# A change to a kernel

A Trainium2 kernel in raw Bass. Each change is traced through the code before it is run; then its result is given, and at the end why.

## The inputs

From the reference program:

~~~python
kernel_name = 'mk_xattn_seq_d2_seqx_r4_1b2e32'
~~~

The reference program's inputs, by name, type and shape:

~~~text
x: float32 [16, 128, 512]
ctx_2048: float32 [16, 128, 512]
mask_BxS2_ik0: int32 [16, 128]
mask_Bx1xSxS2_ff0: float32 [16, 1, 128, 128]
L0_xattn_q_w: float32 [512, 512]
L0_xattn_q_b: float32 [512]
L0_xattn_kv_w: float32 [512, 1024]
L0_xattn_kv_b: float32 [1024]
L0_xattn_out_w: float32 [512, 512]
L0_xattn_out_b: float32 [512]
L0_xattn_postnorm_w: float32 [512]
L0_xattn_mlp_w1: float32 [512, 2048]
L0_xattn_mlp_b1: float32 [2048]
L0_xattn_mlp_w2: float32 [2048, 512]
L0_xattn_mlp_b2: float32 [512]
L1_xattn_Wq: float32 [512, 512]
L1_xattn_bq: float32 [512]
L1_xattn_Wk: float32 [512, 128]
L1_xattn_bk: float32 [128]
L1_xattn_Wv: float32 [512, 128]
L1_xattn_bv: float32 [128]
L1_xattn_Wo: float32 [512, 512]
L1_xattn_bo: float32 [512]
L1_xattn_gamma: float32 [512]
L1_xattn_beta: float32 [512]
~~~

## The kernel

This version passes the check below. Parts that the changes do not touch are left out, as marked.

~~~python
from contextlib import ExitStack
import concourse.bass as bass
from concourse import mybir
F32 = mybir.dt.float32
F32R = mybir.dt.float32r
I32 = mybir.dt.int32
ALU = mybir.AluOpType
ACT = mybir.ActivationFunctionType
AX = mybir.AxisListType
B, R, H = 16, 128, 512
P = 128
KC = H // P
FF = 4 * H
FC = FF // P
EPS = 1e-6
HEADS0, DH0 = 16, 32
HEADS1, KV1, DH1 = 32, 8, 16
GROUPS1 = HEADS1 // KV1
NEWTON = 3
FAR = 3.4028234e38
NEG = -1e30
SB = 4
RC = 2
ROUNDS = KC // RC
HALVES = ("hi", "lo")
PASSES = ((0, 0), (0, 1), (1, 0))
class Walk:
    def __init__(self, per_step):
        self.per_step, self.n, self.it, self.steps = per_step, dict.fromkeys(per_step, 0), None, 0
    def enter(self, it, steps):
        self.it, self.steps, self.entered = it, steps, dict(self.n)
    def leave(self, iterations):
        for name, per in self.per_step.items():
# ... lines 34 to 36 left out
        self.it = None
    def so_far(self, name, slots=1, slot=0):
        before = (self.n[name] - slot + slots - 1) // slots
# ... lines 40 to 43 left out
    def use(self, name, slots=1):
        slot = self.n[name] % slots
        before = self.so_far(name, slots, slot)
# ... lines 47 to 52 left out
class Staging:
# ... lines 54 to 56 left out
        self.first = [sum(len(part) for part in parts[:n]) for n in range(len(parts) + 1)]
# ... lines 58 to 61 left out
        self.hi = top.enter_context(nc.semaphore("staged_hi"))
        self.split = top.enter_context(nc.semaphore("staged_split"))
# ... lines 64 to 72 left out
    def splits(self, u):
        return sum(unit[2] for unit in self.units[:u])
    def load(self, sp, u):
        before = self.sharing(u)[:-1]
        if before:
            sp.wait_ge(self.split, self.splits(before[-1] + 1))
        for parts, cols, frm in self.units[u][1]:
            to = self.view(u)[parts]
            sp.dma_start(to if cols is None else to[:, :, cols], frm).then_inc(self.loaded[self.slot(u)], 16)
    def prefetched(self, n):
        return range(self.first[n], min(self.first[n] + self.SLOTS, self.first[n + 1]))
    def take_hi(self, nc, act, u, targets):
        act.wait_ge(self.loaded[self.slot(u)], self.loads(u))
        for view, (hi, _) in targets:
            nc.scalar.activation(hi, view(self.view(u)), ACT.Copy).then_inc(self.hi, 1)
    def take_lo(self, nc, dve, u, targets):
        for n, (view, (hi, lo)) in enumerate(targets):
            dve.wait_ge(self.hi, self.splits(u) + n + 1)
            nc.vector.tensor_tensor(lo, view(self.view(u)), hi.bitcast(F32), ALU.subtract)\
                .then_inc(self.split, 1)
def whole(staged):
    return staged
def split_product(nc, out, stationary, moving, chunks, first=True, last=True):
    for k in range(chunks):
        for a, b in PASSES:
            mm = nc.tensor.matmul(out, stationary(a, k), moving(b, k),
                                  start=first and k == 0 and (a, b) == PASSES[0],
                                  stop=last and k == chunks - 1 and (a, b) == PASSES[-1])
    return mm
def xattn_kernel(nc, x, ctx_rows, key_mask, add_mask, q_w0, q_b0, kv_w0, kv_b0, out_w0, out_b0, post_w0,
                 w1, b1, w2, b2, Wq, bq, Wk, bk, Wv, bv, Wo, bo, gamma, beta, out):
    with ExitStack() as top:
        ident = top.enter_context(nc.sbuf_tensor("ident", [P, P], F32))
        kept_n = nc.dram_tensor("kept_n", [B, P, KC, R], F32, kind="Internal").ap()
        kept_y = nc.dram_tensor("kept_y", [B, R, H], F32, kind="Internal").ap()
        kept_c = nc.dram_tensor("kept_c", [B, 2, P, KC, R], F32, kind="Internal").ap()
        kept = (kept_n, kept_y, kept_c)
        n_in = top.enter_context(nc.sbuf_tensor("n_in", [P, KC, 2 * R], F32))
        y_rows = [top.enter_context(nc.sbuf_tensor(f"y_rows{i}", [P, H], F32)) for i in range(2)]
        sems = {name: [top.enter_context(nc.semaphore(f"{name}{i}")) for i in range(2)]
                for name in ("n_stored", "y_stored", "c_stored", "y_loaded")}
        sems["n_loaded"] = top.enter_context(nc.semaphore("n_loaded"))
        handed = (kept, n_in, y_rows, sems)
        S = [top.enter_context(nc.psum_tensor(f"S{j}", [P, 512], F32)) for j in range(SB)]
        J = [top.enter_context(nc.psum_tensor(f"J{j}", [P, 512], F32)) for j in range(2)]
        O = top.enter_context(nc.psum_tensor("O", [P, 512], F32))
        T = top.enter_context(nc.psum_tensor("T", [P, 512], F32))
        banks = (S, J, O, T)
        every = slice(0, P)
        half = [slice(2 * u, 2 * u + 2) for u in range(FC // 2)]
        part0 = [(H, [(every, None, by_chunk(q_w0)[:, half[u]])], 1) for u in range(2)]
        part0 += [(2 * H, [(every, None, by_chunk(kv_w0)[:, k:k + 1])], 2) for k in range(KC)]
        part0 += [(H, [(every, None, by_chunk(out_w0)[:, half[u]])], 1) for u in range(2)]
        part1 = []
        for u in range(FC // 2):
            part1 += [(2 * P, [(every, None, by_chunk(w1)[:, :, u * 2 * P:(u + 1) * 2 * P])], 1),
                      (H, [(every, None, by_chunk(w2)[:, half[u]])], 1)]
        KW1 = KV1 * DH1
        o_rows = Wo.rearrange("(g c d) n -> g d c n", c=GROUPS1, d=DH1)
        part2 = [(H, [(every, None, by_chunk(Wq)[:, half[u]])], 1) for u in range(2)]
        part2 += [(2 * KW1, [(every, slice(0, KW1), by_chunk(Wk)), (every, slice(KW1, 2 * KW1), by_chunk(Wv))], 1)]
        part2 += [(H, [(slice(DH1 * g, DH1 * (g + 1)), None, o_rows[g][:, half[u]]) for g in range(KV1)], 1)
                  for u in range(2)]
        staging = Staging(nc, top, [part0, part1, part2], 6)
# ... lines 137 to 144 stand in the diff
def engine_ops(**own):
    assert set(own) <= set(OPS)
    return dict.fromkeys(OPS, lambda *_: None) | own
def attention(nc, top, staging, L, ident, handed, banks, x, ctx_rows, mask, q_b, kv_b, o_b,
              norm_w, norm_b, out):
    S, J, O, T = banks
    (kept_n, kept_y, kept_c), n_in, y_rows, sems = handed
    st = ExitStack()
    def sb(name, shape, dt=F32):
        return st.enter_context(nc.sbuf_tensor(f"{name}_{L}", shape, dt))
    def sem(name):
        return top.enter_context(nc.semaphore(f"{name}_{L}"))
    keys = 2 * R if L == 0 else R
    per_bank = 512 // keys
    scale = 1.0 / DH0 if L == 0 else float(DH1) ** -0.5
    KW, KW1 = H, KV1 * DH1
    KINDS = (0, 1) if L == 0 else (1,)
    with st:
        wq = [sb(f"wq{h}", [P, KC, H], F32R) for h in HALVES]
        wo = [sb(f"wo{h}", [P, KC, H], F32R) for h in HALVES]
        if L == 0:
            wk = [sb(f"wk{h}", [P, KC, KW], F32R) for h in HALVES]
            wv = [sb(f"wv{h}", [P, KC, KW], F32R) for h in HALVES]
        else:
            wc = [sb(f"wc{h}", [P, KC, 2 * KW1], F32R) for h in HALVES]
        bq_all = sb("bq_all", [P, H])
        bo_all = sb("bo_all", [P, H])
        nw_all = sb("nw_all", [P, H])
# ... lines 173 to 178 left out
            nb_all = sb("nb_all", [P, H])
            bc_all = sb("bc_all", [P, 2 * KW1])
            parity = sb("parity", [P, 2])
            cT = [[sb(f"cT{i}{h}", [P, KC, R], F32R) for h in HALVES] for i in range(2)]
            natural_rows = [{1: y_rows[i][:, :]} for i in range(2)]
        resid = [sb(f"resid{i}", [P, H]) for i in range(2)]
        hT = [sb(f"hT{h}", [P, KC, len(KINDS), R], F32R) for h in HALVES]
        of_kind = {kind: n for n, kind in enumerate(KINDS)}
        Qn = sb("Qn", [P, H])
        QT = [[sb(f"QT{i}{h}", [P, KC, R], F32R) for h in HALVES] for i in range(2)]
# ... lines 189 to 195 left out
            Cn = sb("Cn", [P, KW1])
# ... lines 197 to 199 left out
        pr = [sb(f"pr{i}", [P, SB, 512]) for i in range(2)]
        nmax = [sb(f"nmax{i}", [P, SB * per_bank]) for i in range(2)]
        den = [sb(f"den{i}", [P, SB * per_bank]) for i in range(2)]
        rec = [sb(f"rec{i}", [P, SB * per_bank]) for i in range(2)]
        pT = sb("pT", [P, SB, 512])
        aT = [[sb(f"aT{i}{h}", [P, KC, R], F32R) for h in HALVES] for i in range(1 + L)]
        res = sb("res", [P, H])
        nrm = sb("nrm", [P, H])
        stat = sb("stat", [P, 16])
        if L == 1:
            three_halves = sb("three_halves", [P, 1])
            fin = [sb(f"fin{i}", [P, H]) for i in range(2)]
        consts_loaded, zeroed, prepared = map(sem, ("consts_loaded", "zeroed", "prepared"))
# ... lines 213 to 217 left out
            rows_loaded = sems["y_loaded"]
            c_loaded = [sem(f"c_loaded{i}") for i in range(2)]
            parity_ready, c_hi = sem("parity_ready"), sem("c_hi")
        mask_loaded = [sem(f"mask_loaded{i}") for i in range(2)]
        stored = [sem(f"stored{i}") for i in range(2)]
# ... lines 223 to 229 left out
            sem, ("resid_ready", "madd_ready", "hT_hi", "bank_seen", "p_ready", "rec_ready", "normed",
                  "aT_hi", "q_hi", "k_hi", "summed", "squared", "small", "guess_ready", "newton",
                  "root_ready", "nrm_ready", "scaled", "fin_ready"))
# ... lines 233 to 239 left out
        u0 = staging.first[2 * L]
        targets = {}
# ... lines 242 to 252 left out
        end = staging.first[2 * L + 1]
# ... lines 254 to 304 left out
            def exp(j):
                if behind:
                    do["exp"](b, s, 0, j)
# ... lines 308 to 435 left out
        with nc.Block() as block:
# ... lines 437 to 439 left out
                def load_rows(b, s):
                    if L == 0:
                        sp.dma_start(rows[s][:, 0, :], ctx_rows[b]).then_inc(rows_loaded[s], 16)
                        sp.dma_start(rows[s][:, 1, :], x[b]).then_inc(rows_loaded[s], 16)
                    else:
                        sp.dma_start(y_rows[s][:, :], kept_y[b]).then_inc(rows_loaded[s], 16)
                def load_mask(b, s):
                    if L == 0:
                        sp.dma_start(mrow[s][:, :], mask[b].partition_broadcast(P)).then_inc(mask_loaded[s], 16)
                    else:
                        sp.dma_start(madd[s][:, :], mask[b, 0]).then_inc(mask_loaded[s], 16)
                def load_context(b, s):
                    for h in range(2):
                        sp.dma_start(cT[s][h][:, :, :].bitcast(F32), kept_c[b, h]).then_inc(c_loaded[s], 16)
# ... lines 454 to 478 left out
                def turn(b, s, kind):
                    j, n = w.use("J", 2)
                    if kind == 0:
                        turned[:] = [(J_taken[j], n + 1)]
# ... lines 483 to 485 left out
                        sp.dma_start(kept_c[b, h], hT[h][:, :, 0, :].bitcast(F32)).then_inc(sems["c_stored"][s], 16)
# ... lines 487 to 489 left out
                def store(b, s):
                    sp.wait_ge(*finished[0])
                    sp.dma_start(kept_n[b], n_out[s][:, :, :]).then_inc(sems["n_stored"][s], 16)
# ... lines 493 to 515 left out
                        sp.wait_ge(sems["y_stored"][s], 16 * (B // 2))
                        sp.wait_ge(sems["c_stored"][s], 32 * (B // 2))
# ... lines 518 to 605 left out
                            act.wait_ge(sems["c_stored"][1 - s], m * 32)
# ... lines 607 to 609 left out
                def query(b, s):
                    w.use("J")
# ... lines 612 to 618 left out
                def context(b, s):
                    w.use("J")
                def value(b, s, kind):
                    w.use("J")
                def turn_query(b, s):
                    _, n = w.use("T")
                    act.wait_ge(T_full, n + 1)
                    nc.scalar.activation(QT[s][0][:, :, :], T[:, :].rearrange("p (k r) -> p k r", k=KC),
                                         ACT.Copy, scale=scale).then_inc(q_hi, 1)
# ... lines 628 to 636 left out
                def scores(b, s, r):
                    w.use("S")
# ... lines 639 to 650 left out
                def probs(b, s, r):
                    _, n = w.use("S")
                    for j in range(1, SB, 2):
                        act.wait_ge(S_full[j], n + 1)
                        nc.scalar.activation(pT[:, j, :], S[j][:, :], ACT.Copy).then_inc(S_taken[j], 1)
                def output(b, s):
                    j, n = w.use("J", 2)
                    if L == 0:
                        act.wait_ge(J_taken[j], n + 1)
                        nc.scalar.activation(nrm[:, :], res[:, :], ACT.Square, accum_out=stat[:, 0:1])\
                            .then_inc(squared, 1)
# ... lines 662 to 685 left out
                def turn(b, s, kind):
                    low[kind] = w.use("J", 2)
# ... lines 688 to 710 left out
                        def by_group(t):
                            return t[:, :].rearrange("p (g c d) -> p g c d", c=GROUPS1, d=DH1)
# ... lines 713 to 727 left out
                        def heads(t):
                            return t[:, KW1:2 * KW1].rearrange("p (m a d) -> p a m d", a=2, d=DH1)[:, a]
# ... lines 730 to 755 left out
                def scores(b, s, r):
                    _, scored[r] = w.use("S")
# ... lines 758 to 782 left out
                def probs(b, s, r):
                    _, n = w.use("S")
                    for j in range(0, SB, 2):
                        dve.wait_ge(S_full[j], n + 1)
                        nc.vector.tensor_copy(pT[:, j, :], S[j][:, :]).then_inc(S_taken[j], 1)
# ... lines 788 to 863 left out
            def _(pe):
# ... lines 865 to 915 left out
                def turn_context(b, s):
                    pe.wait_ge(*natural["context"])
                    j, n = w.use("J", 2)
                    natural["turned_context"] = (J_taken[j], n + 1)
                    pe.wait_ge(J_taken[j], n)
                    nc.tensor.transpose(J[j][:, 0:R], Cn[:, :], ident[:, :]).then_inc(J_full[j], 1)
# ... lines 922 to 924 left out
                def scores(b, s, r):
# ... lines 926 to 928 left out
                    for c in range(RC):
                        for qh, kh in PASSES:
                            for j in range(SB):
# ... lines 932 to 936 left out
                                if c == RC - 1 and (qh, kh) == PASSES[-1]:
                                    mm.then_inc(S_full[j], 1)
                turned = {}
                def probs(b, s, r):
# ... lines 941 to 943 left out
                    for j in range(SB):
# ... lines 945 to 950 left out
                        mm.then_inc(S_full[j], 1)
                def values(b, s, r):
                    _, n = w.use("O")
                    pe.wait_ge(O_taken, n)
                    for j in range(SB):
                        pe.wait_ge(S_taken[j], turned[r] + 1)
                    if L == 0:
                        for c in range(RC):
                            for kind in range(2):
                                for j in range(SB):
                                    head = 4 * (RC * r + c) + j
                                    at = (c * 2 + kind) * R
                                    mm = nc.tensor.matmul(O[32 * j:32 * (j + 1), c * R:(c + 1) * R],
                                                          V[s][:, kind, head * DH0:(head + 1) * DH0],
                                                          pT[:, j, at:at + R], start=kind == 0, stop=kind == 1)
                    else:
                        for a in range(2):
                            for j in range(SB):
                                mm = nc.tensor.matmul(O[32 * j:32 * (j + 1), 0:RC * R], V[s][:, j, a, :],
                                                      pT[:, j, a * RC * R:(a + 1) * RC * R],
                                                      start=a == 0, stop=a == 1)
                    mm.then_inc(O_full, 1)
                def output(b, s):
                    pe.wait_ge(O_taken, w.event("done") * ROUNDS)
                    j, n = w.use("J", 2)
                    pe.wait_ge(J_taken[j], n)
                    split_product(nc, J[j][:, :], lambda h, k: aT[s if L else 0][h][:, k, :], lambda h, k: wo[h][:, k, :], KC)\
                        .then_inc(J_full[j], 1)
                def finish(b, s):
                    if L == 0:
                        _, n = w.use("T")
                        pe.wait_ge(T_taken, n)
                        pe.wait_ge(nrm_ready, w.so_far("done"))
                        for k in range(KC):
                            mm = nc.tensor.transpose(T[:, k * R:(k + 1) * R], nrm[:, k * P:(k + 1) * P], ident[:, :])
                        mm.then_inc(T_full, 1)
                all_entries(pe, w, engine_ops(weights_ready=weights_ready, turn=turn, query=query, key=key, value=value,
# ... lines 988 to 993 stand in the diff
    LAG = 2
    RING = 4
    st = ExitStack()
    def sb(name, shape, dt=F32):
        return st.enter_context(nc.sbuf_tensor(f"{name}_m", shape, dt))
    def sem(name):
        return top.enter_context(nc.semaphore(f"{name}_m"))
    with st:
        up = [sb(f"up{h}", [P, KC, FF], F32R) for h in HALVES]
        down = [sb(f"down{h}", [P, FC, H], F32R) for h in HALVES]
        b1_part = sb("b1_part", [P, FC, 1])
        b2_all = sb("b2_all", [P, H])
        nT = [[sb(f"nT{i}{h}", [P, KC, PR], F32R) for h in HALVES] for i in range(2)]
        g = [sb(f"g{i}", [P, PR]) for i in range(RING)]
        gs = [[sb(f"g{i}{h}", [P, PR], F32R) for h in HALVES] for i in range(RING)]
        resid = [sb(f"resid{t}", [P, H]) for t in range(2)]
        y_out = [sb(f"y_out{r}", [P, H]) for r in range(2)]
        consts_loaded = sem("consts_loaded")
        J_full = [sem(f"J_full{i}") for i in range(2)]
        J_taken = [sem(f"J_taken{i}") for i in range(2)]
        A_full = [sem(f"A_full{i}") for i in range(4)]
        A_taken = [sem(f"A_taken{i}") for i in range(4)]
        resid_loaded = [sem(f"resid_loaded{t}") for t in range(2)]
        resid_ready = [sem(f"resid_ready{t}") for t in range(2)]
        n_hi, n_split, g_hi, g_split = map(sem, ("n_hi", "n_split", "g_hi", "g_split"))
        PER_PAIR = dict(J=FC, g=FC, pair=1, n=1)
        u0 = staging.first[1]
        targets = {}
# ... lines 1022 to 1034 left out
        with nc.Block() as block:
            @block.sync
            def _(sp):
                with nc.allow_non_contiguous_dma(reason="2048 bias values, one per partition and chunk"):
                    sp.dma_start(b1_part[:, :, :], b1.rearrange("(c p a) -> p c a", p=P, a=1))\
                        .then_inc(consts_loaded, 16)
                sp.dma_start(b2_all[:, :], b2.partition_broadcast(P)).then_inc(consts_loaded, 16)
                for r in range(2):
                    sp.dma_start(resid[r][:, :], x[r]).then_inc(resid_loaded[r], 16)
                def load_n(i):
                    sp.wait_ge(n_split, i)
                    for r in range(2):
                        sp.dma_start(n_in[:, :, r * R:(r + 1) * R], kept_n[i * 2 + r]).then_inc(sems["n_loaded"], 16)
                def store_y(i, t, taken):
                    for r in range(2):
                        sp.wait_ge(A_taken[2 * t + r], taken)
                        sp.dma_start(kept_y[i * 2 + r], y_out[r][:, :]).then_inc(sems["y_stored"][r], 16)
                def load_residual(i, t, taken):
                    store_y(i - 1, 1 - t, taken)
                    for r in range(2):
                        sp.dma_start(resid[r][:, :], x[i * 2 + r]).then_inc(resid_loaded[r], 16)
# ... lines 1056 to 1069 left out
                    sp.wait_ge(sems["y_stored"][s], 16)
                    sp.dma_start(y_rows[s][:, :], kept_y[s]).then_inc(sems["y_loaded"][s], 16)
# ... lines 1072 to 1075 left out
            def _(pool):
                pool.wait_ge(consts_loaded, 32)
                with pool.Fori(0, PAIRS) as i:
                    for t in range(2):
                        pool.wait_ge(resid_loaded[t], i * 16 + 16)
                        pool.tensor_tensor(resid[t][:, :], resid[t][:, :], b2_all[:, :], ALU.add)\
                            .then_inc(resid_ready[t], 1)
# ... lines 1083 to 1134 left out
                            dve.wait_ge(sems["y_stored"][r], i * 16)
# ... lines 1136 to 1189 left out
    for i, (shape, dtype) in enumerate(_OUTS):
# ... lines 1191 to 1195 left out
~~~

## The check

Each version is built for the chip and then run in the instruction-level simulator with its race detector on. The run must end, and the outputs must be finite and agree with the reference within bounds. A version can fail by a data race, a semaphore race, a deadlock, NaN or inf, wrong values, a read of memory that it has not written, or a refusal by the build. The simulator fills memory that was never written with NaN and refuses most reads of bytes that still belong to an earlier tile.

## Change 1, to the kernel above

~~~diff
--- before.py
+++ after.py
@@ -137,8 +137,7 @@
         attention(nc, top, staging, 0, ident, handed, banks, x, ctx_rows, key_mask, q_b0,
                   (kv_b0,), out_b0, post_w0, None, None)
         mlp(nc, top, staging, handed, S, J, x, b1, b2)
-        attention(nc, top, staging, 1, ident, handed, banks, x, ctx_rows, add_mask, bq,
-                  (bk, bv), bo, gamma, beta, out)
+        second_attention(nc, top, staging, ident, handed, banks, add_mask, bq, bk, bv, bo, gamma, beta, out)
 OPS = ("weights", "weights_ready", "turn", "turn_low", "query", "key", "value", "turn_query", "context",
        "turn_context", "scores", "mask", "exp", "normalise", "probs", "values", "output", "moments", "root",
        "norm", "affine", "residual", "projected", "finish", "load", "keep", "store")
@@ -988,6 +987,533 @@
                                               turn_query=turn_query, context=context, turn_context=turn_context,
                                               scores=scores, probs=probs, values=values, output=output,
                                               finish=finish, projected=projected))
+class Entry:
+    def __init__(self, n, it=None):
+        self.n, self.it, self.s = n, it, n % 2
+    def plus(self, d):
+        return Entry(self.n + d, self.it)
+    def exists(self):
+        return self.it is not None or 0 <= self.n < B
+    def count(self, per, more=0):
+        fixed = self.n * per + more
+        return fixed if self.it is None else self.it * (2 * per) + fixed
+    def uses(self, per):
+        fixed = (self.n // 2 + 1) * per
+        return fixed if self.it is None else self.it * per + fixed
+    def index(self):
+        return self.n if self.it is None else self.it * 2 + self.n
+def wait(eng, sem, value):
+    if not isinstance(value, int) or value > 0:
+        eng.wait_ge(sem, value)
+def all_periods(eng, period):
+    for n in (-1, 0, 1):
+        period(Entry(n))
+    with eng.Fori(0, (B - 4) // 2) as it:
+        period(Entry(2, it))
+        period(Entry(3, it))
+    for n in (B - 2, B - 1, B):
+        period(Entry(n))
+def second_attention(nc, top, staging, ident, handed, banks, mask, q_b, k_b, v_b, o_b, norm_w, norm_b, out):
+    S, G, O, T = banks
+    PT = (O, T)
+    (_, kept_y, kept_c), _, y_rows, sems = handed
+    STEPS, EIGHT = ROUNDS * SB, 2 * SB
+    scale = float(DH1) ** -0.5
+    KW1 = KV1 * DH1
+    st = ExitStack()
+    def sb(name, shape, dt=F32):
+        return st.enter_context(nc.sbuf_tensor(f"{name}_1", shape, dt))
+    def sem(name):
+        return top.enter_context(nc.semaphore(f"{name}_1"))
+    with st:
+        wq = [sb(f"wq{h}", [P, KC, H], F32R) for h in HALVES]
+        wo = [sb(f"wo{h}", [P, KC, H], F32R) for h in HALVES]
+        wc = [sb(f"wc{h}", [P, KC, 2 * KW1], F32R) for h in HALVES]
+        bq_all, bo_all, nw_all, nb_all = (sb(n, [P, H]) for n in ("bq_all", "bo_all", "nw_all", "nb_all"))
+        bc_all = sb("bc_all", [P, 2 * KW1])
+        parity = sb("parity", [P, 2])
+        three_halves = sb("three_halves", [P, 1])
+        cT = [[sb(f"cT{i}{h}", [P, KC, R], F32R) for h in HALVES] for i in range(2)]
+        madd = [sb(f"madd{i}", [P, R]) for i in range(2)]
+        resid = [sb(f"resid{i}", [P, H]) for i in range(2)]
+        hT = [sb(f"hT{h}", [P, KC, R], F32R) for h in HALVES]
+        Qn = sb("Qn", [P, H])
+        QT = [[sb(f"QT{i}{h}", [P, KC, R], F32R) for h in HALVES] for i in range(2)]
+        Cn = sb("Cn", [P, KW1])
+        KT = [[sb(f"KT{i}{h}", [P, 2, R], F32R) for h in HALVES] for i in range(2)]
+        V = [sb(f"V{i}", [P, SB, 2, 32]) for i in range(2)]
+        pr = [sb(f"pr{k}", [P, 2 * RC, R]) for k in range(STEPS)]
+        nmax = [sb(f"nmax{k}", [P, 2 * RC]) for k in range(STEPS)]
+        den = [sb(f"den{r}", [P, RC * EIGHT]) for r in range(ROUNDS)]
+        rec = [sb(f"rec{r}", [P, RC * EIGHT, DH1]) for r in range(ROUNDS)]
+        pT = [sb(f"pT{r}", [P, SB, RC, 2, R]) for r in range(ROUNDS)]
+        an = [sb(f"an{r}", [P, RC * R]) for r in range(ROUNDS)]
+        inv = [sb(f"inv{r}", [P, RC * R]) for r in range(ROUNDS)]
+        aT = [[sb(f"aT{i}{h}", [P, KC, R], F32R) for h in HALVES] for i in range(2)]
+        res, nrm = sb("res", [P, H]), sb("nrm", [P, H])
+        stat = sb("stat", [P, 16])
+        fin = [sb(f"fin{i}", [P, H]) for i in range(2)]
+        y_loaded = sems["y_loaded"]
+        consts_loaded, prepared, parity_ready = map(sem, ("consts_loaded", "prepared", "parity_ready"))
+        mask_loaded, c_loaded, stored = ([sem(f"{n}{i}") for i in range(2)] for n in ("mask_loaded", "c_loaded", "stored"))
+        turned, q_full, qt_full, c_full, ct_full, s_full, o_full, out_full = map(
+            sem, ("turned", "q_full", "qt_full", "c_full", "ct_full", "s_full", "o_full", "out_full"))
+        p_full, copied = ([sem(f"{n}{i}") for i in range(2)] for n in ("p_full", "copied"))
+        r_full, r_spread = map(sem, ("r_full", "r_spread"))
+        a_seen, moments_seen, scores_seen = map(sem, ("a_seen", "moments_seen", "scores_seen"))
+        h_hi, q_hi, k_hi, exped = map(sem, ("h_hi", "q_hi", "k_hi", "exped"))
+        h_ready, q_added, q_ready, c_ready, k_ready, masked, rec_ready, a_scaled, res_ready = map(
+            sem, ("h_ready", "q_added", "q_ready", "c_ready", "k_ready", "masked", "rec_ready", "a_scaled", "res_ready"))
+        summed, small, guess_ready, nrm_ready = map(sem, ("summed", "small", "guess_ready", "nrm_ready"))
+        a_hi, a_ready, resid_ready, newton, root_ready, scaled, fin_ready = map(
+            sem, ("a_hi", "a_ready", "resid_ready", "newton", "root_ready", "scaled", "fin_ready"))
+        SMALL = 3
+        u0, end = staging.first[2], staging.first[3]
+        QUERY, CONTEXT, OUT = (u0, u0 + 1), u0 + 2, (end - 2, end - 1)
+        targets = {CONTEXT: [(whole, [w_[:, :, :] for w_ in wc])]}
+        for n in range(2):
+            ks = slice(2 * n, 2 * n + 2)
+            targets[QUERY[n]] = [(whole, [w_[:, ks, :] for w_ in wq])]
+            targets[OUT[n]] = [(whole, [w_[:, ks, :] for w_ in wo])]
+        with nc.Block() as block:
+            @block.sync
+            def _(sp):
+                def load_context(e):
+                    for h in range(2):
+                        sp.dma_start(cT[e.s][h][:, :, :].bitcast(F32), kept_c[e.index(), h])\
+                            .then_inc(c_loaded[e.s], 16)
+                def load_mask(e):
+                    sp.dma_start(madd[e.s][:, :], mask[e.index(), 0]).then_inc(mask_loaded[e.s], 16)
+                def load_rows(e):
+                    sp.dma_start(y_rows[e.s][:, :], kept_y[e.index()]).then_inc(y_loaded[e.s], 16)
+                def store(e):
+                    sp.wait_ge(fin_ready, e.count(1, 1))
+                    sp.dma_start(out[e.index()], fin[e.s][:, :]).then_inc(stored[e.s], 16)
+                def period(b):
+                    if b.exists() and b.plus(2).exists():
+                        sp.wait_ge(resid_ready, b.count(1, 1))
+                        sp.wait_ge(turned, b.count(1, 1))
+                        load_rows(b.plus(2))
+                        sp.wait_ge(c_full, b.count(1, 1))
+                        load_context(b.plus(2))
+                    if b.plus(-2).exists():
+                        store(b.plus(-2))
+                    if b.exists() and b.plus(2).exists():
+                        sp.wait_ge(masked, b.count(STEPS, STEPS))
+                        load_mask(b.plus(2))
+                for s in range(2):
+                    sp.wait_ge(sems["y_stored"][s], 16 * (B // 2))
+                    sp.wait_ge(sems["c_stored"][s], 32 * (B // 2))
+                    sp.nop().then_inc(stored[s], 16)
+                load_context(Entry(0))
+                load_mask(Entry(0))
+                for to, frm in [(bq_all[:, :], q_b), (bc_all[:, 0:KW1], k_b), (bc_all[:, KW1:2 * KW1], v_b),
+                                (bo_all[:, :], o_b), (nw_all[:, :], norm_w), (nb_all[:, :], norm_b)]:
+                    sp.dma_start(to, frm.partition_broadcast(P)).then_inc(consts_loaded, 16)
+                load_context(Entry(1))
+                load_mask(Entry(1))
+                for u in range(u0, end):
+                    if u not in staging.prefetched(2):
+                        staging.load(sp, u)
+                all_periods(sp, period)
+                store(Entry(B - 1))
+                for s in range(2):
+                    sp.wait_ge(stored[s], 16 * (B // 2 + 1))
+            @block.gpsimd
+            def _(pool):
+                for s in range(2):
+                    pool.memset(V[s][:, :, :, :], 0.0).then_inc(prepared, 1)
+                pool.memset(three_halves[:, :], 1.5).then_inc(prepared, 1)
+                pool.wait_ge(prepared, 3)
+                pool.wait_ge(consts_loaded, 96)
+                pool.nop().then_inc(scaled, 1)
+                def residual(e):
+                    wait(pool, res_ready, e.count(1, -1))
+                    pool.wait_ge(y_loaded[e.s], e.uses(16))
+                    pool.tensor_tensor(resid[e.s][:, :], y_rows[e.s][:, :], bo_all[:, :], ALU.add)\
+                        .then_inc(resid_ready, 1)
+                def attended(e, r):
+                    if r == 0:
+                        wait(pool, out_full, e.count(1, -1))
+                    hi, lo = (t[:, RC * r:RC * (r + 1), :].rearrange("p c r -> p (c r)") for t in aT[e.s])
+                    pool.wait_ge(a_scaled, e.count(ROUNDS, r + 1))
+                    pool.nop().then_inc(a_seen, 1)
+                    pool.tensor_copy(hi, an[r][:, :]).then_inc(a_hi, 1)
+                    pool.wait_ge(a_hi, e.count(ROUNDS, r + 1))
+                    pool.tensor_tensor(lo, an[r][:, :], hi.bitcast(F32), ALU.subtract).then_inc(a_ready, 1)
+                def root(e):
+                    y, t, h = (stat[:, c:c + 1] for c in (2, 3, 10))
+                    pool.wait_ge(guess_ready, e.count(1, 1))
+                    step = 0
+                    for _ in range(NEWTON):
+                        for to, in0, in1, op in ((t, y, y, ALU.mult), (t, t, h, ALU.mult),
+                                                 (t, t, three_halves[:, :], ALU.add), (y, y, t, ALU.mult)):
+                            step += 1
+                            pool.tensor_tensor(to, in0, in1, op).then_inc(newton, 1)
+                            pool.wait_ge(newton, e.count(4 * NEWTON, step))
+                    pool.nop().then_inc(root_ready, 1)
+                def affine(e):
+                    pool.wait_ge(nrm_ready, e.count(1, 1))
+                    pool.wait_ge(stored[e.s], e.uses(16))
+                    pool.tensor_tensor(fin[e.s][:, :], nrm[:, :], nw_all[:, :], ALU.mult).then_inc(scaled, 1)
+                    pool.wait_ge(scaled, e.count(1, 2))
+                    pool.tensor_tensor(fin[e.s][:, :], fin[e.s][:, :], nb_all[:, :], ALU.add).then_inc(fin_ready, 1)
+                def period(b):
+                    if b.plus(-2).exists():
+                        root(b.plus(-2))
+                    if b.plus(-1).exists():
+                        attended(b.plus(-1), 1)
+                    if b.plus(-2).exists():
+                        affine(b.plus(-2))
+                    if b.plus(1).exists():
+                        residual(b.plus(1))
+                    if b.exists():
+                        attended(b, 0)
+                all_periods(pool, period)
+                root(Entry(B - 1))
+                affine(Entry(B - 1))
+            @block.scalar
+            def _(act):
+                def turn(e):
+                    act.wait_ge(turned, e.count(1, 1))
+                    nc.scalar.activation(hT[0][:, :, :], G[1][:, :].rearrange("p (k r) -> p k r", k=KC), ACT.Copy)\
+                        .then_inc(h_hi, 1)
+                def turn_query(e):
+                    act.wait_ge(qt_full, e.count(1, 1))
+                    nc.scalar.activation(QT[e.s][0][:, :, :], G[0][:, :].rearrange("p (k r) -> p k r", k=KC),
+                                         ACT.Copy, scale=scale).then_inc(q_hi, 1)
+                def turn_context(e):
+                    act.wait_ge(ct_full, e.count(1, 1))
+                    for a in range(2):
+                        last = nc.scalar.activation(KT[e.s][0][:, a, :], G[0][:, 0:R], ACT.Copy,
+                                                    scale=parity[:, a:a + 1])
+                    last.then_inc(k_hi, 1)
+                def exp(e, k):
+                    r, j = k // SB, k % SB
+                    act.wait_ge(masked, e.count(STEPS, k + 1))
+                    if j == 0:
+                        wait(act, rec_ready, e.count(ROUNDS, r - 1))
+                    for i in range(2 * RC):
+                        at = (i // 2) * EIGHT + 2 * j + i % 2
+                        last = nc.scalar.activation(pr[k][:, i, :], pr[k][:, i, :], ACT.Exp, bias=nmax[k][:, i:i + 1],
+                                                    scale=-1.0, accum_out=den[r][:, at:at + 1])
+                    last.then_inc(exped, 1)
+                def copy(e, k):
+                    r, j = k // SB, k % SB
+                    act.wait_ge(p_full[1], e.count(SB, k // 2 + 1))
+                    wait(act, o_full, e.count(ROUNDS, r - 1))
+                    nc.scalar.activation(pT[r][:, j, :, :, :].rearrange("p c a k -> p (c a k)"), PT[1][:, :], ACT.Copy)\
+                        .then_inc(copied[1], 1)
+                def spread(e, r):
+                    act.wait_ge(r_full, e.count(ROUNDS, r + 1))
+                    wait(act, a_scaled, e.count(ROUNDS, r - 1))
+                    nc.scalar.activation(inv[r][:, :], G[r][:, 0:RC * R], ACT.Copy).then_inc(r_spread, 1)
+                def period(b):
+                    before, after = b.plus(-1), b.plus(1)
+                    if b.exists():
+                        exp(b, 0)
+                    if before.exists():
+                        copy(before, 7)
+                    if b.exists():
+                        exp(b, 1)
+                    if before.exists():
+                        spread(before, 1)
+                    if b.exists():
+                        exp(b, 2)
+                        copy(b, 1)
+                        exp(b, 3)
+                    if after.exists():
+                        turn_query(after)
+                    if b.exists():
+                        exp(b, 4)
+                        copy(b, 3)
+                        exp(b, 5)
+                    if after.exists():
+                        turn_context(after)
+                    if b.it is None and b.n == -1:
+                        for u in OUT:
+                            staging.take_hi(nc, act, u, targets[u])
+                    if b.exists():
+                        spread(b, 0)
+                        exp(b, 6)
+                        copy(b, 5)
+                    if b.plus(2).exists():
+                        turn(b.plus(2))
+                    if b.exists():
+                        exp(b, 7)
+                turn(Entry(0))
+                for u in QUERY + (CONTEXT,):
+                    staging.take_hi(nc, act, u, targets[u])
+                act.wait_ge(parity_ready, 2)
+                all_periods(act, period)
+            @block.vector
+            def _(dve):
+                halves = ident[:, :].rearrange("p (m a d) -> p a m d", a=2, d=DH1)
+                for a in range(2):
+                    nc.vector.tensor_reduce(parity[:, a:a + 1], halves[:, a], AX.XY, ALU.add).then_inc(parity_ready, 1)
+                def turn(e):
+                    dve.wait_ge(h_hi, e.count(1, 1))
+                    nc.vector.tensor_tensor(hT[1][:, :, :], G[1][:, :].rearrange("p (k r) -> p k r", k=KC),
+                                            hT[0][:, :, :].bitcast(F32), ALU.subtract).then_inc(h_ready, 1)
+                def query(e):
+                    def by_group(t):
+                        return t[:, :].rearrange("p (g c d) -> p g c d", c=GROUPS1, d=DH1)
+                    dve.wait_ge(q_full, e.count(1, 1))
+                    nc.vector.tensor_tensor(Qn[:, :].rearrange("p (c g d) -> p g c d", c=GROUPS1, d=DH1),
+                                            by_group(G[0]), by_group(bq_all), ALU.add).then_inc(q_added, 1)
+                def turn_query(e):
+                    dve.wait_ge(q_hi, e.count(1, 1))
+                    nc.vector.scalar_tensor_tensor(QT[e.s][1][:, :, :], G[0][:, :].rearrange("p (k r) -> p k r", k=KC),
+                                                   scale, QT[e.s][0][:, :, :].bitcast(F32), ALU.mult, ALU.subtract)\
+                        .then_inc(q_ready, 1)
+                def context(e):
+                    def heads(t, a):
+                        return t[:, KW1:2 * KW1].rearrange("p (m a d) -> p a m d", a=2, d=DH1)[:, a]
+                    dve.wait_ge(c_full, e.count(1, 1))
+                    nc.vector.tensor_tensor(Cn[:, :], G[1][:, 0:KW1], bc_all[:, 0:KW1], ALU.add)
+                    for a in range(2):
+                        last = nc.vector.tensor_tensor(V[e.s][:, :, a, a * DH1:(a + 1) * DH1],
+                                                       heads(G[1], a), heads(bc_all, a), ALU.add)
+                    last.then_inc(c_ready, 1)
+                def turn_context(e):
+                    dve.wait_ge(k_hi, e.count(1, 1))
+                    for a in range(2):
+                        last = nc.vector.scalar_tensor_tensor(
+                            KT[e.s][1][:, a, :], G[0][:, 0:R], parity[:, a:a + 1],
+                            KT[e.s][0][:, a, :].bitcast(F32), ALU.mult, ALU.subtract)
+                    last.then_inc(k_ready, 1)
+                def mask_max(e, k):
+                    j = k % SB
+                    if k == 0:
+                        dve.wait_ge(mask_loaded[e.s], e.uses(16))
+                    if j == 0:
+                        dve.wait_ge(s_full, e.count(ROUNDS, k // SB + 1))
+                    wait(dve, p_full[k % 2], e.count(SB, k // 2 - SB + 1))
+                    dve.nop().then_inc(scores_seen, 1)
+                    for i in range(2 * RC):
+                        last = nc.vector.tensor_tensor_reduce(
+                            pr[k][:, i, :], S[j][:, i * R:(i + 1) * R], madd[e.s][:, :], -1.0, FAR, ALU.add, ALU.min,
+                            nmax[k][:, i:i + 1])
+                    last.then_inc(masked, 1)
+                def invert(e, r):
+                    dve.wait_ge(exped, e.count(STEPS, SB * r + SB))
+                    nc.vector.reciprocal(rec[r][:, :, :], den[r][:, :].unsqueeze(2).broadcast_to([P, RC * EIGHT, DH1]))\
+                        .then_inc(rec_ready, 1)
+                def copy(e, k):
+                    r, j = k // SB, k % SB
+                    dve.wait_ge(p_full[0], e.count(SB, k // 2 + 1))
+                    nc.vector.tensor_copy(pT[r][:, j, :, :, :].rearrange("p c a k -> p (c a k)"), PT[0][:, :])\
+                        .then_inc(copied[0], 1)
+                def attended(e, r):
+                    dve.wait_ge(o_full, e.count(ROUNDS, r + 1))
+                    wait(dve, a_ready, e.count(ROUNDS, r - 1))
+                    dve.wait_ge(r_spread, e.count(ROUNDS, r + 1))
+                    nc.vector.tensor_tensor(an[r][:, :], G[r][:, 0:RC * R], inv[r][:, :], ALU.mult)\
+                        .then_inc(a_scaled, 1)
+                def output(e):
+                    dve.wait_ge(out_full, e.count(1, 1))
+                    dve.wait_ge(resid_ready, e.count(1, 1))
+                    nc.vector.tensor_tensor(res[:, :], G[1][:, :], resid[e.s][:, :], ALU.add).then_inc(res_ready, 1)
+                def moments(e):
+                    m, y, t, h = (stat[:, c:c + 1] for c in (1, 2, 3, 10))
+                    dve.wait_ge(res_ready, e.count(1, 1))
+                    nc.vector.bn_stats(stat[:, 4:10], res[:, :]).then_inc(summed, 1)
+                    dve.wait_ge(summed, e.count(1, 1))
+                    dve.nop().then_inc(moments_seen, 1)
+                    nc.vector.bn_aggr(stat[:, 0:2], stat[:, 4:10]).then_inc(small, 1)
+                    dve.wait_ge(small, e.count(SMALL, 1))
+                    nc.vector.tensor_scalar(stat[:, 11:12], m, EPS, None, ALU.add).then_inc(small, 1)
+                    dve.wait_ge(small, e.count(SMALL, 2))
+                    nc.vector.tensor_scalar(h, stat[:, 11:12], -0.5, None, ALU.mult)
+                    nc.vector.tensor_scalar(t.bitcast(I32), stat[:, 11:12].bitcast(I32), 1, None,
+                                            ALU.logical_shift_right).then_inc(small, 1)
+                    dve.wait_ge(small, e.count(SMALL, 3))
+                    nc.vector.tensor_scalar(y.bitcast(I32), t.bitcast(I32), -1.0, float(0x5F3759DF), ALU.mult,
+                                            ALU.add).then_inc(guess_ready, 1)
+                def norm(e):
+                    dve.wait_ge(root_ready, e.count(1, 1))
+                    dve.wait_ge(scaled, e.count(1, 1))
+                    nc.vector.tensor_scalar(nrm[:, :], res[:, :], stat[:, 0:1], stat[:, 2:3],
+                                            ALU.subtract, ALU.mult).then_inc(nrm_ready, 1)
+                def period(b):
+                    before, after = b.plus(-1), b.plus(1)
+                    if b.exists():
+                        mask_max(b, 2)
+                    if before.exists():
+                        copy(before, 6)
+                        invert(before, 1)
+                    if b.exists():
+                        mask_max(b, 3)
+                        copy(b, 0)
+                    if after.exists():
+                        query(after)
+                    if b.exists():
+                        mask_max(b, 4)
+                    if before.exists():
+                        attended(before, 1)
+                    if b.exists():
+                        mask_max(b, 5)
+                        copy(b, 2)
+                    if after.exists():
+                        turn_query(after)
+                        context(after)
+                    if b.plus(-2).exists():
+                        norm(b.plus(-2))
+                    if b.exists():
+                        mask_max(b, 6)
+                        invert(b, 0)
+                        copy(b, 4)
+                        mask_max(b, 7)
+                    if after.exists():
+                        turn_context(after)
+                    if b.it is None and b.n == -1:
+                        for u in OUT:
+                            staging.take_lo(nc, dve, u, targets[u])
+                    if before.exists():
+                        output(before)
+                    if after.exists():
+                        mask_max(after, 0)
+                    if b.plus(2).exists():
+                        turn(b.plus(2))
+                    if before.exists():
+                        moments(before)
+                    if b.exists():
+                        attended(b, 0)
+                    if after.exists():
+                        mask_max(after, 1)
+                turn(Entry(0))
+                for u in QUERY + (CONTEXT,):
+                    staging.take_lo(nc, dve, u, targets[u])
+                dve.wait_ge(consts_loaded, 96)
+                dve.wait_ge(prepared, 3)
+                all_periods(dve, period)
+                norm(Entry(B - 1))
+            @block.tensor
+            def _(pe):
+                def turn(e):
+                    pe.wait_ge(y_loaded[e.s], e.uses(16))
+                    wait(pe, res_ready, e.count(1, -2))
+                    for k in range(KC):
+                        mm = nc.tensor.transpose(G[1][:, k * R:(k + 1) * R], y_rows[e.s][:, k * P:(k + 1) * P],
+                                                 ident[:, :])
+                    mm.then_inc(turned, 1)
+                def query(e):
+                    if e.it is None and e.n == 0:
+                        pe.wait_ge(staging.split, staging.splits(QUERY[1] + 1))
+                    pe.wait_ge(h_ready, e.count(1, 1))
+                    wait(pe, a_scaled, e.count(ROUNDS, -3))
+                    split_product(nc, G[0][:, :], lambda h, k: hT[h][:, k, :], lambda h, k: wq[h][:, k, :], KC)\
+                        .then_inc(q_full, 1)
+                def turn_query(e):
+                    pe.wait_ge(q_added, e.count(1, 1))
+                    for c in range(KC):
+                        mm = nc.tensor.transpose(G[0][:, c * R:(c + 1) * R], Qn[:, c * P:(c + 1) * P], ident[:, :])
+                    mm.then_inc(qt_full, 1)
+                def context(e):
+                    if e.it is None and e.n == 0:
+                        pe.wait_ge(staging.split, staging.splits(CONTEXT + 1))
+                    pe.wait_ge(c_loaded[e.s], e.uses(32))
+                    wait(pe, a_scaled, e.count(ROUNDS, -2))
+                    split_product(nc, G[1][:, 0:2 * KW1], lambda h, k: cT[e.s][h][:, k, :],
+                                  lambda h, k: wc[h][:, k, :], KC).then_inc(c_full, 1)
+                def turn_context(e):
+                    pe.wait_ge(c_ready, e.count(1, 1))
+                    pe.wait_ge(q_ready, e.count(1, 1))
+                    nc.tensor.transpose(G[0][:, 0:R], Cn[:, :], ident[:, :]).then_inc(ct_full, 1)
+                def scores(e, r):
+                    if r == 0:
+                        pe.wait_ge(k_ready, e.count(1, 1))
+                    wait(pe, masked, e.count(STEPS, SB * r))
+                    for c in range(RC):
+                        for qh, kh in PASSES:
+                            for j in range(SB):
+                                strip = slice(32 * j, 32 * (j + 1))
+                                mm = nc.tensor.matmul(S[j][:, c * 256:(c + 1) * 256],
+                                                      QT[e.s][qh][strip, RC * r + c, :], KT[e.s][kh][strip, :, :],
+                                                      start=(qh, kh) == PASSES[0], stop=(qh, kh) == PASSES[-1])
+                    mm.then_inc(s_full, 1)
+                def probs(e, k):
+                    t = k % 2
+                    pe.wait_ge(exped, e.count(STEPS, k + 1))
+                    wait(pe, copied[t], e.count(SB, k // 2))
+                    for i in range(2 * RC):
+                        mm = nc.tensor.transpose(PT[t][:, i * R:(i + 1) * R], pr[k][:, i, :], ident[:, :])
+                    mm.then_inc(p_full[t], 1)
+                def inverse(e, r):
+                    if r == 0:
+                        wait(pe, a_scaled, e.count(ROUNDS, -1))
+                    else:
+                        wait(pe, res_ready, e.count(1))
+                    pe.wait_ge(rec_ready, e.count(ROUNDS, r + 1))
+                    for c in range(RC):
+                        mm = nc.tensor.transpose(G[r][:, c * R:(c + 1) * R], rec[r][:, c * EIGHT:(c + 1) * EIGHT, :],
+                                                 ident[:, :])
+                    mm.then_inc(r_full, 1)
+                def values(e, r):
+                    pe.wait_ge(r_spread, e.count(ROUNDS, r + 1))
+                    for t in range(2):
+                        pe.wait_ge(copied[t], e.count(SB, 2 * r + 2))
+                    for a in range(2):
+                        for j in range(SB):
+                            mm = nc.tensor.matmul(G[r][32 * j:32 * (j + 1), 0:RC * R], V[e.s][:, j, a, :],
+                                                  pT[r][:, j, :, a, :], start=a == 0, stop=a == 1)
+                    mm.then_inc(o_full, 1)
+                def output(e, half):
+                    if e.it is None and e.n == 0:
+                        pe.wait_ge(staging.split, staging.splits(end))
+                    if half == 0:
+                        pe.wait_ge(a_scaled, e.count(ROUNDS, 2))
+                        wait(pe, c_ready, min(e.n + 3, B) if e.it is None else e.count(1, 3))
+                    pe.wait_ge(a_ready, e.count(ROUNDS, half + 1))
+                    for k in (2 * half, 2 * half + 1):
+                        for a, b in PASSES:
+                            mm = nc.tensor.matmul(G[1][:, :], aT[e.s][a][:, k, :], wo[b][:, k, :],
+                                                  start=k == 0 and (a, b) == PASSES[0],
+                                                  stop=k == KC - 1 and (a, b) == PASSES[-1])
+                    if half == 1:
+                        mm.then_inc(out_full, 1)
+                def period(b):
+                    before, after = b.plus(-1), b.plus(1)
+                    if before.exists():
+                        probs(before, 7)
+                    if after.exists():
+                        query(after)
+                    if b.exists():
+                        probs(b, 0)
+                    if before.exists():
+                        inverse(before, 1)
+                    if b.exists():
+                        scores(b, 1)
+                        probs(b, 1)
+                    if before.exists():
+                        values(before, 1)
+                    if b.exists():
+                        probs(b, 2)
+                    if after.exists():
+                        turn_query(after)
+                        context(after)
+                    if b.exists():
+                        probs(b, 3)
+                    if before.exists():
+                        output(before, 0)
+                    if after.exists():
+                        turn_context(after)
+                    if b.exists():
+                        probs(b, 4)
+                    if before.exists():
+                        output(before, 1)
+                    if b.exists():
+                        inverse(b, 0)
+                    if after.exists():
+                        scores(after, 0)
+                    if b.exists():
+                        probs(b, 5)
+                        values(b, 0)
+                        probs(b, 6)
+                    if b.plus(2).exists():
+                        turn(b.plus(2))
+                turn(Entry(0))
+                all_periods(pe, period)
 def mlp(nc, top, staging, handed, S, J, x, b1, b2):
     (kept_n, kept_y, _), n_in, y_rows, sems = handed
     PAIRS, PR = B // 2, 2 * R
~~~

### Trace

1. Inventory of the diff.
 - Hunk 1: the second `attention` call becomes `second_attention(...)`, with the same `banks` and handed semaphores.
 - Hunk 2, helpers: `Entry` (`count`, `uses`, `index`), `wait`, and `all_periods` with periods -1, 0, 1, a loop of six trips over n = 2 and 3, then 14, 15, 16.
 - Hunk 2, memory: S is 4 banks, G is the two J banks, and PT is (O, T). There are new SBUF tensors (eight `pr`, two `pT`, `an`, `inv`, `rec`) and about fifty semaphores.
 - Hunk 2, SP: loads of cT, madd and y_rows, and stores of fin.
 - Hunk 2, Pool: resid, aT split, Newton, affine.
 - Hunk 2, ACT: hT, QT, KT, exp, odd pT copies, inv.
 - Hunk 2, DVE: the low parts, mask, reciprocal, even pT copies, scaling, moments.
 - Hunk 2, PE: everything that writes G, S and PT.

2. Space. Does the new block fit? Weights take 40960 B, constants about 9.2 KiB, `pr` 16384, `pT` 16384, and cT, QT and aT 8192 each. With the rest the sum is near 140000 B per partition. The outer tensors and four staging slots add about 24.5 KiB. That is far under 208 KiB.

3. Index arithmetic. In the loop with it=0 and n=2, `count(1,1)` is 3. With it=5 and n=3 it is 10+3+1=14, which is entry 13. `uses(16)` for n=2, it=0 gives 32, the second load on slot 0. `plus(-2)` gives n=0 and `uses` 16. `plus(2)` from 13 gives 15. These agree with the unrolled values at 14.

4. Handed semaphores. The MLP leaves `y_loaded[s]` at 16, and `turn(Entry(0))` waits for 16. `y_stored` ends at 128 and `c_stored` at 256, matching the waits `16 * (B // 2)` and `32 * (B // 2)`. `stored` starts with a nop adding 16. With eight stores it reaches 144, the final wait. Part 2 has five units and four slots, so the first four units are prefetched and SP loads the last one here.

5. G[1] handoffs in period b, in PE order: `inverse(b-1,1)`, `values(b-1,1)`, `context(b+1)`, `output(b-1,·)`, `turn(b+2)`.
 - Before `inverse(b-1,1)`, the earlier `turn(b+1)` must have been read. `query(b+1)` waits `h_ready`, count b+2, ahead of it.
 - `values` waits `r_spread`.
 - `context(b+1)` waits `a_scaled` at 2(b+1)-2 = 2b, the scaling of (b-1,1).
 - `output` waits `c_ready` at (b-1)+3 = b+2, the context of b+1.
 - `turn(b+2)` waits `res_ready` at b, which is `output(b-1)`.
 All five are closed.

6. G[0] handoffs in period b: `query(b+1)`, `turn_query(b+1)`, `turn_context(b+1)`, `inverse(b,0)`, `values(b,0)`.
 - `query(b+1)` waits `a_scaled` at 2b-1, which is `attended(b-1,0)`.
 - `turn_query` waits `q_added`, and `turn_context` waits `q_ready`, which DVE posts after `q_hi`.
 - `values(b,0)` waits `r_spread` 2b+1.
 The remaining edge is from `turn_context(b+1)` to `inverse(b,0)`.

7. That edge: what keeps `inverse(b,0)` off G[0] until ACT and DVE have read the transposed context? The readers are `nc.scalar.activation(KT[e.s][0][:, a, :], G[0][:, 0:R]...)`, then DVE's `scalar_tensor_tensor(KT[e.s][1]..., G[0][:, 0:R]...)`, which posts `k_ready`. The writer is `nc.tensor.transpose(G[r][:, c * R:(c + 1) * R], rec[r]...)` with r=0, columns 0 to 255. For r=0 it has two waits: `wait(pe, a_scaled, e.count(ROUNDS, -1))` and `rec_ready`. For b=0 the first value is -1 and is skipped. For b=2 it is 3, already met by the wait in `query(3)`. The second is 2b+1.

8. Does `rec_ready` 2b+1 imply the reads? DVE's order in period b is `mask_max(b, 6)`, `invert(b, 0)`, `copy(b, 4)`, `mask_max(b, 7)`, then `turn_context(after)`. The increment therefore precedes the DVE read. `invert(b,0)` itself waits `exped` 8b+4, which is `exp(b,3)`. ACT reads the transposed context in G[0] only after `exp(b,5)`. No edge comes from there.

9. Can an earlier PE wait supply it? Between the two come `probs(b,4)` and `output(b-1,·)`.
 - `probs(b,4)` waits `exped` 8b+5, which ACT posts before `copy(b,3)`, `exp(b,5)` and `turn_context(b+1)`. It also waits `copied[0]` 4b+2, which is `copy(b,2)`.
 - `output(b-1,·)` waits `c_ready` b+2, `a_scaled` 2b and `a_ready` 2b. All derive from DVE and Pool work before the DVE context read.
 - `k_ready` appears on PE only in `scores(after, 0)`, and that call follows `inverse(b, 0)`.
 No path covers either reader.

10. Numbers for b=0. PE writes context 1 into G[0], passes `probs(0,4)` at `exped`=5, finds no `output(-1)`, and starts `inverse(0,0)` at `rec_ready`=1. ACT may still be in `exp(0,5)`, four activations, before touching G[0]. DVE's read needs ACT's `k_hi`=2, later still. The PE write then shares bank and quadrants with ACT and DVE reads. The Trainium skill's PSUM page says such pairs on one bank and quadrant collide and must be guarded by semaphore. The overwrite would also give KT reciprocal data instead of keys.

11. Could a deadlock come first? `scores(b+1,0)` needs `k_ready`, which needs ACT after `exp(b,5)`. That needs `masked` 8b+6, posted by DVE earlier. ACT's `spread(b,0)` needs `r_full`, which PE gives before `scores`. Pool's `residual(b+1)` waits `res_ready` b, reachable through `output(b-1)`. Root, norm and affine for b-2 progress in that order. No cycle appears.

12. Other places. The PT banks alternate DVE and ACT readers, and each `probs` waits for the previous `copied[t]`. The S banks wait `masked` 8b+4r. V[s] is rewritten after `c_full(b+1)`, which follows `values(b-1,1)` on PE; the TensorE page has matmuls completing in order. Pool touches SBUF only, so its operands are legal.

13. Weighing. Counts, space and progress hold. The unordered G[0] pair recurs in periods 0 to 14 and needs no rare schedule to lack an order. The race detector should report it before output values are compared. The forecast is a data race on PSUM bank G[0], between the reciprocal transpose and the context readers.

Verdict before the run: it fails with a data race (chance of passing: 7 in 100).

### Result

The version failed with a data race.

~~~text
PsumBankConflict: PSUM bank conflict (core 0): PE WRITE(J0) and the earlier Activation READ(J0) both use PSUM bank 4, partitions 0-31, and nothing orders them: the earlier instruction is Activation instruction #795 and engine PE is only synchronized with Activation instructions through #788.
Prior Instruction I-6210 : ACT Activation out=[dt.float32r@KT1hi_1_set+128:[[256, 128], [1, 128]]] in=[dt.float32@J0_set:[[512, 128], [1, 128]], 0, dt.float32@parity_1_set+1:[[2, 128], [1, 1]], 0] func=ActivationFunctionType.Copy  update:S[k_hi_1]++1
Current Instruction I-7506 :  PE Matmult wait:S[rec_ready_1]>=1 out=[dt.float32@J0_set:[[512, 128], [1, 128]]] in=[dt.float32@ident_set:[[128, 128], [1, 128]], dt.float32@rec0_1_set:[[256, 128], [1, 128]]] start_tensor_calc=True stop_tensor_calc=True is_transpose=True tile_size=(128, 128) tile_position=(0, 0) 
~~~

## Trying a fix

Steps 7 to 10 found it: I-7506 is `inverse(0, 0)`, released by `rec_ready_1`>=1; I-6210 is Activation's context read, #795, beyond #788, bank 4 (J0). The repair needs `k_ready` of entry b+1, at most `B`, before `inverse(b, 0)`; this covers both readers.

~~~diff
--- before.py
+++ after.py
@@ -1443,4 +1443,5 @@
                     if r == 0:
                         wait(pe, a_scaled, e.count(ROUNDS, -1))
+                        wait(pe, k_ready, min(e.n + 2, B) if e.it is None else e.count(1, 2))
                     else:
                         wait(pe, res_ready, e.count(1))
~~~

`k_ready` at b+2 follows DVE's read, which itself waits for `k_hi`, so both readers precede the transpose. The cap covers entry 15, which has no successor. DVE reaches `turn_context` after `copy(b, 4)`, fed by `probs(b, 4)`, which PE issues before `inverse(b, 0)`; ACT's `spread(b, 0)` comes later, so no cycle forms. The other G handoffs recount closed. The remaining risk is a later fault that this early stop hid. Chance of passing: 85 in 100.

The patched version failed with a data race.

~~~text
RaceCondition: Single-core race (core 0)
WRITE(res_1) without proper synchronization with prior op READ(res_1) which is DVE instruction #1491, but this WRITE is only synchronized with DVE instructions through #1490.
Prior Instruction I-6930 : DVE TensorScalarPtr wait:S[scaled_1]>=R[DVE_tmp_6926] out=[dt.float32@nrm_1_set:[[512, 128], [1, 512]]] in=[dt.float32@res_1_set:[[512, 128], [1, 512]], dt.float32@stat_1_set:[[16, 128], [1, 1]], dt.float32@stat_1_set+2:[[16, 128], [1, 1]]] op0=AluOpType.subtract reverse0=False op1=AluOpType.mult reverse1=False apply_transpose=False is_tensor_scalar_addr=False is_scalar_tensor_tensor=False is_tensor_tensor_scan=False negate_second_output=False  update:S[nrm_ready_1]++1
[cut]
~~~

### A second try, on top of the first

The J0 fault is gone; a second one that it hid now shows. DVE #1491, I-6930, is `norm`: it reads `res`, writes `nrm` and posts `nrm_ready_1`. The message is cut before the writer, but the only printed line that writes this `res` is the `res_ready` line of DVE's `output`.

In period b, DVE issues `context(b+1)`, then `norm(b-2)`, then `output(b-1)`. The `out_full` that `output` awaits comes from PE after a wait for `c_ready`, posted just before `norm`; hence through #1490. For these two DVE instructions, issue order does not count as completion. The change's own `output` lacks the wait.

The repair needs `nrm_ready` at e before `output(e)` overwrites `res`. Standing there, it also covers `moments(e)`, whose `bn_aggr` and guess overwrite `stat` columns 0 and 2, which the same `norm` reads.

~~~diff
--- before.py
+++ after.py
@@ -1314,4 +1314,5 @@
                     dve.wait_ge(out_full, e.count(1, 1))
                     dve.wait_ge(resid_ready, e.count(1, 1))
+                    wait(dve, nrm_ready, e.count(1))
                     nc.vector.tensor_tensor(res[:, :], G[1][:, :], resid[e.s][:, :], ALU.add).then_inc(res_ready, 1)
                 def moments(e):
~~~

`norm(e-1)` brings `nrm_ready` to e; entry 0 skips the wait. That `norm` is issued earlier on DVE, so no cycle arises, and in the loop Entry(1, it) gives 2*it+1. Other same-engine reuses recount as returning through another engine: `an` by `a_ready`, `nrm` by `scaled`, `rec` by `s_full`, `pT` by `p_full`. The risk left is wrong values or one more hidden pair. Chance of passing: 80 in 100.

The patched version passed the check.

The last run confirms that the `res` report is gone and that the check passes with both waits. Both edits cure the unordered pairs and leave the change whole. The first gives up the overlap of `inverse(b, 0)` with the context readers; the second makes `output` wait for `norm` on its own engine. The `k_ready` edit removed the J0 report by its own run; the patched version was not run on a chip.

## Why change 1 failed

The deciding rule is in the message and in the Trainium skill's PSUM page: two engines on one bank and quadrant need a semaphore. Before the change, the printed `turn_context` took a J bank only after `pe.wait_ge(J_taken[j], n)`; `inverse` has no such count for the last readers.

By that page a chip would be exposed to a collision error and wrong reads. That is not run.

The second report shows the detector's rule for one engine such as DVE: a rewrite needs a completion that is known from a wait or an explicit drain, even where the read stands earlier in the same queue. For `res` only the detector's report is printed; it does not show that a chip would go wrong there.

The trace in hindsight. The forecast of a data race was right, and steps 7 to 10 decided it. The trace did not find the second race, over `res` on DVE, which the first report hid; its handoff lists follow the PSUM banks and leave out such same-engine reuse.

Step 9 is false in "Between the two come `probs(b,4)` and `output(b-1,·)`". `output(before, 0)`, which holds the `a_scaled` and `c_ready` waits, stands before `turn_context(after)`. Of the two halves only `output(before, 1)` lies between, waiting on `a_ready` 2b. The missing edge stays missing.

Step 2 is slightly off in "about 9.2 KiB": the constants take 9228 B, about 9.0 KiB. The total near 140000 B stands.

The entry state of `y_loaded` and the stored counts in step 4 rested partly on left-out lines. The patched version settles in the simulator that they meet the waits, and that with the two added waits no deadlock follows, as step 11 argued without them.

To carry over. When several engines take turns in one PSUM bank, list for each access the earlier accesses of other engines to the same bank and quadrant, reads included and whatever the columns. For each of these find a wait, issued before the new access on its engine, whose increment follows the earlier access directly or through other waits. The increment for the new operand's readiness may be posted earlier in the reader's own queue than the read. Make the same list for SBUF tensors that one engine both reads and rewrites: there too the race detector needs the read's completion known from a wait, which may come through another engine, or from an explicit drain.
